# A change to a kernel

A Trainium2 kernel in raw Bass. Each change is traced through the code before it is run; then its result is given, and at the end why.

## The inputs

From the reference program:

~~~python
kernel_name = 'mk_metaformer_d4_conv_nchw512_r4_a529e8'
~~~

The reference program's inputs, by name, type and shape:

~~~text
x: float32 [4, 128, 16, 16]
L0_conv_w_top: float32 [16, 128, 1, 1]
L0_conv_b_top: float32 [16]
L0_conv_w_center: float32 [16, 128, 1, 1]
L0_conv_b_center: float32 [16]
L0_conv_w_bottom: float32 [128, 128, 3, 3]
L0_conv_b_bottom: float32 [128]
L0_conv_w_out: float32 [128, 128, 3, 3]
L0_conv_b_out: float32 [128]
L0_ffn_gate_w: float32 [1, 128, 8]
L0_ffn_experts: float32 [8, 128, 128]
L1_conv_K_w: float32 [49, 128]
L1_conv_K_b: float32 [49]
L1_conv_conv0_w: float32 [128, 128]
L1_conv_conv0_b: float32 [128]
L1_conv_ln_w: float32 [128, 7, 7]
L1_conv_ln_b: float32 [128, 7, 7]
L1_conv_conv1_w: float32 [128, 128]
L1_conv_conv1_b: float32 [128]
L1_ffn_Wg: float32 [128, 8]
L1_ffn_W1: float32 [8, 128, 512]
L1_ffn_W2: float32 [8, 512, 128]
L2_conv_w_offset: float32 [3, 1, 3]
L2_conv_w_deform: float32 [1, 1, 3]
L2_conv_b_deform: float32 [1]
L2_ffn_Wg: float32 [128, 8]
L2_ffn_W1: float32 [8, 128, 512]
L2_ffn_b1: float32 [8, 512]
L2_ffn_W2: float32 [8, 512, 128]
L2_ffn_b2: float32 [8, 128]
L3_conv_conv_w: float32 [128, 1, 1, 1]
L3_conv_scale: float32 [1]
L3_conv_wf: float32 [1]
L3_ffn_w1: float32 [8, 128, 256]
L3_ffn_b1: float32 [8, 256]
L3_ffn_w2: float32 [8, 256, 128]
L3_ffn_b2: float32 [8, 128]
L3_ffn_wg: float32 [128, 8]
L3_ffn_bg: float32 [8]
~~~

## The kernel

This version passes the check below. Parts that the changes do not touch are left out, as marked.

~~~python
from contextlib import ExitStack
import numpy as np
import concourse.bass as bass
from concourse import mybir
F32 = mybir.dt.float32
F32R = mybir.dt.float32r
BF16 = mybir.dt.bfloat16
ALU = mybir.AluOpType
ACT = mybir.ActivationFunctionType
AX = mybir.AxisListType
C = 128
B = 4
SIDE = 16
PIX = SIDE * SIDE
N = B * PIX
HALF = N // 2
TT = N // C
PAD = SIDE + 2
PAB = 16
E = 8
TOPK0 = N // B // E
KW = 7
KK = KW * KW
POOL_T = 5
TH = 0.01
SALIENCY_AREA = 56 * 56
BIG = 3.0e38
GRID = SIDE + KW // 2
FREQ = (GRID * GRID - 1) // 2
QF = -(-(1 + 3 * FREQ) // C)
PARAM = {}
for _name, _cols in [
    ("b_bottom", 1), ("b_out", 1), ("b_top", 1), ("b_center", 1), ("w_top", PAB), ("w_center", PAB),
    ("gate_w", E), ("K_w", KK), ("K_b", 1), ("conv0_w", C), ("conv0_b", 1), ("ln_w", KK), ("ln_b", KK),
    ("conv1_w", C), ("conv1_b", C), ("Wg1", E), ("w_offset", 9), ("w_deform", 3), ("b_deform", 1),
    ("Wg2", E), ("L2_b1", E * 4), ("L2_b2", E), ("conv_w", C), ("scale", 1), ("wf", 1),
    ("wg3", E), ("bg3", E), ("L3_b1", E * 2), ("L3_b2", E),
]:
    PARAM[_name] = (sum(c for _, c in PARAM.values()), _cols)
PARAM_COLS = sum(c for _, c in PARAM.values())
CONST = {}
for _name, _cols in [("center", C), ("mean", C), ("eps6", 1), ("eps5", 1), ("ident", C), ("ones", C),
                     ("minus_i", 1), ("shift", 3 * C), ("base", 3 * C)]:
    CONST[_name] = (sum(c for _, c in CONST.values()), _cols)
NORM_CONSTS = CONST["ident"][0]
CONST_COLS = sum(c for _, c in CONST.values())
UNITS = 2 * E
MOE = [
    dict(layer=1, ln=3, q=4, act="Silu", router="Wg1", b1=None, b2=None),
    dict(layer=2, ln=5, q=4, act="Gelu", router="Wg2", b1="L2_b1", b2="L2_b2"),
    dict(layer=3, ln=7, q=2, act="Relu", router="wg3", b1="L3_b1", b2="L3_b2"),
]
START_CLOCK = 7
STAGGERED = (1, 7)
LN_EPS = ["eps6", "eps5"] * 4
SIGNALS = [
    "x0_loaded", "x1_loaded", "params_loaded", "norm_consts_loaded", "consts_loaded", "wb_loaded", "wo_loaded", "we_loaded", "dft_loaded", "rows_stored", "scores0_in", "scores1_in",
    "moe1_loaded", "moe2_loaded", "moe3_loaded", "stored",
    "borders_zero", "quiet_zero", "wb_split", "wo_split", "we_split", "pool_step",
    "centered", "squared", "variance", "log_var", "rstd", "normed", "norm_hi", "norm_lo",
    "dve_step",
    "proj_done", "top_ready", "center_ready", "scores_done", "score_max", "max_turned", "max_diag", "max_spread",
    "neg_max", "exp_done", "exp_summed", "exp_recip",
    "bottom_done", "bottom_biased", "bottom_turned", "bottom_ready", "mixed", "mix_added", "mix_hi", "mix_lo",
    "out_conv_done", "x1_ready",
    "gates_done", "expert_out", "expert_kept", "sink_in", "sink_sum", "plan_turned", "plan_ready",
    "gate_ready", "gated", "gated_sum", "pool_gated", "pool_sum",
    "picked", "picked_turned", "combined", "combined_turned", "x2_ready",
    "keys_done", "key_max", "key_exp", "key_diag", "key_turned", "key_ready", "img_turned", "img_ready_act", "img_ready_dve",
    "filt_done", "filt_in", "filt0_done", "stat_in", "stat_sum", "filt_rstd_ln", "filt_rstd", "filt_act", "filt1_done", "filt1_ready",
    "img_freq", "img_freq_kept", "filt_freq", "freq_mult", "img_back", "x3_ready",
    "pooled_in", "offset_done", "pos_ready", "dist_done", "hat_ready", "deform_done", "deform_exp", "x5_ready",
    "alpha_in", "one_added", "sal_done", "sal_rectified", "sal_ready", "sal_sig", "x7_ready",
    "logits_done", "exp_in", "exp_out", "routed", "route_turned", "rows_ready",
    "w1_split", "w2_high", "w2_split", "hidden_sums", "bias_kept", "hidden", "hidden_hi_act", "hidden_hi_dve", "hidden_lo", "part_sums", "scaled",
    "state_added",
]
def metaformer(nc, dram, out):
    ctx = ExitStack()
    with ctx:
        def sb(name, shape, dt=F32, scope=ctx):
            return scope.enter_context(nc.sbuf_tensor(name, shape, dt))
        s = {name: ctx.enter_context(nc.semaphore(name)) for name in SIGNALS}
        x = sb("x", [C, N])
        xn = sb("xn", [C, N])
        xh = sb("xh", [C, N], F32R)
        xl = sb("xl", [C, N], F32R)
        sq = sb("sq", [C, N])
        rstd = sb("rstd", [C, N])
        par = sb("par", [C, PARAM_COLS])
        cst = sb("cst", [C, CONST_COLS])
        quiet = sb("quiet", [C, 512], BF16)
        wa = sb("wa", [C, E, 1024])
        wb = sb("wb", [C, E, 1024])
        dft_x = sb("dft_x", [C, 2, QF * C])
        dft_k = sb("dft_k", [KK, QF * C])
        dft_o = sb("dft_o", [C, QF, PIX])
        shiftw = sb("shiftw", [C, 3, C])
        small = sb("small", [C, 1024])
        ps = ctx.enter_context(nc.psum_tensor("ps", [C, 8, 512], F32))
        with ExitStack() as scope:
            xp = sb("xp", [C, B, PAD, PAD], scope=scope)
            xph = sb("xph", [C, B, PAD, PAD], F32R, scope)
            xpl = sb("xpl", [C, B, PAD, PAD], F32R, scope)
            yp = sb("yp", [C, B, PAD, PAD], scope=scope)
            w33 = sb("w33", [C, 2, 9 * C], scope=scope)
            w33h = sb("w33h", [C, 2, 9 * C], F32R, scope)
            w33l = sb("w33l", [C, 2, 9 * C], F32R, scope)
            expo = sb("expo", [C, B, 2, PIX], scope=scope)
# ... lines 110 to 130 left out
        with ExitStack() as scope:
            hid = sb("hid", [C, 2, 4, 512], scope=scope)
            hidh = sb("hidh", [C, 2, 4, 512], F32R, scope)
            hidl = sb("hidl", [C, 2, 4, 512], F32R, scope)
            rows = sb("rows", [E, N], scope=scope)
            scores_all = sb("scores_all", [C, 2, N], scope=scope)
            wst_h = sb("wst_h", [C, 2, 1024], F32R, scope)
            wst_l = sb("wst_l", [C, 2, 1024], F32R, scope)
        parts = rstd
        at = [0]
        def piece(cols, rows=C):
            at[0] += cols
            assert at[0] <= 1024
            return small[0:rows, at[0] - cols:at[0]]
# ... lines 145 to 153 left out
        def p(name, rows=C):
            at0, cols = PARAM[name]
            return par[0:rows, at0:at0 + cols]
        def k(name, rows=C):
            at0, cols = CONST[name]
            return cst[0:rows, at0:at0 + cols]
        ident = k("ident")
        def half(t, h):
            return t[:, h * HALF:(h + 1) * HALF]
        def bank(n, rows=C, cols=512, first=0):
            return ps[0:rows, n, first:first + cols]
        def f32(t):
            return t.bitcast(F32)
        def tiles(t):
            return t.rearrange("p (t e) -> p t e", e=E)
        def over(t, n):
            return t.unsqueeze(2).to_broadcast([t.shape[0], t.shape[1], n])
        def again(t, n):
            return t.unsqueeze(1).to_broadcast([t.shape[0], n, t.shape[1]])
        def inside(t, b):
            return t[:, b, 1:1 + SIDE, 1:1 + SIDE]
        def x_ready(eng, version, h):
            if version == 0:
                eng.wait_ge(s[f"x{h}_loaded"], 16)
            elif version in (4, 6, 8):
                eng.wait_ge(s["state_added"], UNITS * (version // 2 - 1) - 1 + h)
            else:
                eng.wait_ge(s[f"x{version}_ready"], h + 1)
        def wait_count(eng, name, value):
            if not isinstance(value, int) or value > 0:
                eng.wait_ge(s[name], value)
        CHUNKS = [sum(MOE[j]["q"] for j in range(m)) * UNITS for m in range(3)]
        block = ctx.enter_context(nc.Block())
        @block.sync
        def _(sp):
            def load_scores(m, e, q):
                sp.dma_start(scores_all[:, q, :], dram["rows"][m, bass.ds(e, 1), :].to_broadcast([C, N])).then_inc(s[f"scores{q}_in"], 16)
            def spread_scores(m):
                sp.wait_ge(s["rows_ready"], 2 * m + 2)
                sp.dma_start(dram["rows"][m], rows[:]).then_inc(s["rows_stored"], 16)
                sp.wait_ge(s["rows_stored"], 16 * (m + 1))
                for q in range(2):
                    wait_count(sp, "scaled", UNITS * m + 2 * (q - 1))
                    load_scores(m, q, q)
                with sp.Fori(0, E // 2 - 1) as i:
                    for q in range(2):
                        sp.wait_ge(s["scaled"], i * 4 + (UNITS * m + 2 * (q + 1)))
                        load_scores(m, i * 2 + (q + 2), q)
            sp.dma_start(cst[:, 0:NORM_CONSTS], dram["consts"][:, 0:NORM_CONSTS]).then_inc(s["norm_consts_loaded"], 16)
            for h in range(2):
                sp.dma_start(half(x, h).rearrange("p (b n) -> p b n", b=2),
                             dram["x"][2 * h:2 * h + 2].rearrange("b c n -> c b n")).then_inc(s[f"x{h}_loaded"], 16)
            sp.dma_start(par[:], dram["params"]).then_inc(s["params_loaded"], 16)
            sp.dma_start(w33[:, 0], dram["w_bottom"]).then_inc(s["wb_loaded"], 16)
            sp.dma_start(cst[:, NORM_CONSTS:], dram["consts"][:, NORM_CONSTS:]).then_inc(s["consts_loaded"], 16)
            sp.dma_start(w33[:, 1], dram["w_out"]).then_inc(s["wo_loaded"], 16)
            sp.dma_start(we[:], dram["w_experts"]).then_inc(s["we_loaded"], 16)
            sp.dma_start(wa[:], dram["moe1"]).then_inc(s["moe1_loaded"], 16)
            sp.dma_start(dft_x[:], dram["dft_x"]).then_inc(s["dft_loaded"], 16)
            sp.dma_start(dft_k[:], dram["dft_k"]).then_inc(s["dft_loaded"], 16)
            sp.dma_start(dft_o[:], dram["dft_o"]).then_inc(s["dft_loaded"], 16)
            sp.wait_ge(s["x2_ready"], 2)
            sp.dma_start(wb[:], dram["moe2"]).then_inc(s["moe2_loaded"], 16)
            spread_scores(0)
            sp.wait_ge(s["w2_split"], E)
            sp.dma_start(wa[:, :, 0:512], dram["moe3"]).then_inc(s["moe3_loaded"], 16)
            spread_scores(1)
            spread_scores(2)
            for h in range(2):
                x_ready(sp, 8, h)
                sp.dma_start(out[2 * h:2 * h + 2].rearrange("b c n -> c b n"),
                             half(x, h).rearrange("p (b n) -> p b n", b=2)).then_inc(s["stored"], 16)
            sp.wait_ge(s["stored"], 32)
        @block.gpsimd
        def _(pool):
# ... lines 229 to 231 left out
            def split(hi, lo, src, done, n):
                pool.tensor_copy(hi, src).then_inc(s["pool_step"], 1)
                pool.wait_ge(s["pool_step"], n)
                pool.tensor_tensor(lo, src, f32(hi), ALU.subtract).then_inc(done, 1)
# ... lines 236 to 253 left out
            for m, spec in enumerate(MOE):
                src = wb if spec["layer"] == 2 else wa
                unit0 = UNITS * m
                if m == 0:
                    x_ready(pool, 2, 1)
                pool.wait_ge(s[f"moe{spec['layer']}_loaded"], 16)
                def split_half(e, q, first, done):
                    at0, at1 = first * spec["q"] * C, (first + 1) * spec["q"] * C
                    pool.tensor_copy(wst_h[:, q, at0:at1], src[:, e, at0:at1])
                    pool.drain()
                    pool.tensor_tensor(wst_l[:, q, at0:at1], src[:, e, at0:at1], f32(wst_h[:, q, at0:at1]),
                                       ALU.subtract).then_inc(s[done], 1)
                def split_first(e, q):
                    wait_count(pool, "hidden_sums", e * (2 * spec["q"]) + (CHUNKS[m] - 2 * spec["q"]))
                    split_half(e, q, 0, "w1_split")
                def split_second(e, q, high_by_act=False):
                    if high_by_act:
                        at0, at1 = spec["q"] * C, 2 * spec["q"] * C
                        pool.tensor_tensor(wst_l[:, q, at0:at1], src[:, e, at0:at1], f32(wst_h[:, q, at0:at1]),
                                           ALU.subtract).then_inc(s["w2_split"], 1)
                        return
                    wait_count(pool, "part_sums", e * 2 + (unit0 - 2))
                    split_half(e, q, 1, "w2_split")
                def add_parts(e, halves=(0, 1), high_by_act=False):
                    for h in halves:
                        if high_by_act and h == 1:
                            pool.wait_ge(s["w2_high"], e + 1)
                        pool.wait_ge(s["scaled"], e * 2 + (unit0 + h + 1))
                        pool.tensor_tensor(half(x, h), half(x, h), half(parts, h), ALU.add).then_inc(s["state_added"], 1)
                for q in range(2):
                    split_first(q, q)
                    split_second(q, q)
                with pool.Fori(0, E // 2 - 1) as i:
                    for q in range(2):
                        split_first(i * 2 + (q + 2), q)
                        add_parts(i * 2 + q, high_by_act=spec["layer"] == 3)
                        split_second(i * 2 + (q + 2), q, spec["layer"] == 3)
                add_parts(E - 2)
                add_parts(E - 1, halves=(0,))
        @block.tensor
        def _(pe):
            def mm3(o, wh, wl, xhi, xlo, start=True, stop=True):
                pe.matmul(o, wh, xhi, start=start, stop=False)
                pe.matmul(o, wl, xhi, start=False, stop=False)
                return pe.matmul(o, wh, xlo, start=False, stop=stop)
            def center(n, h):
                x_ready(pe, n, h)
                pe.matmul(bank(h), k("center"), half(x, h), start=True, stop=True).then_inc(s["centered"], 1)
            def variance(n, h):
                pe.wait_ge(s["squared"], 2 * n + h + 1)
                pe.matmul(bank(2 + h), k("mean"), half(sq, h), start=True, stop=True).then_inc(s["variance"], 1)
            def norm(n):
                if n in STAGGERED:
                    for h in range(2):
                        if (n, h) != (1, 0):
                            center(n, h)
                            variance(n, h)
                else:
                    for h in range(2):
                        center(n, h)
                    for h in range(2):
                        variance(n, h)
            def keep_clock(n, b):
                for _ in range(n):
                    pe.matmul(bank(b), quiet[:, 0:C], quiet[:], start=True, stop=True)
            pe.wait_ge(s["quiet_zero"], 1)
            keep_clock(START_CLOCK, 7)
            pe.wait_ge(s["norm_consts_loaded"], 16)
            norm(0)
            pe.wait_ge(s["params_loaded"], 16)
            for h in range(2):
                pe.wait_ge(s["normed"], h + 1)
                window = xp[:, 2 * h:2 * h + 2, 1:1 + SIDE, 1:1 + SIDE]
                for w, b0 in (("w_top", 0), ("w_center", 2)):
                    pe.matmul(bank(b0 + h, PAB), p(w), window, start=True, stop=True).then_inc(s["proj_done"], 1)
            def conv33(which, hi, lo, hi_done, lo_done, n0, done, halves=(0, 1), between={}):
                for h in halves:
                    pe.wait_ge(hi_done, n0 + h + 1)
                    pe.wait_ge(lo_done, n0 + h + 1)
                    for t in range(9):
# ... lines 334 to 337 left out
                        wl = w33l[:, which, t * C:(t + 1) * C]
                        win = (slice(None), slice(2 * h, 2 * h + 2), slice(dy, dy + SIDE), slice(dx, dx + SIDE))
                        last = mm3(bank(4 + h), wh, wl, hi[win], lo[win], start=(t == 0), stop=(t == 8))
                    last.then_inc(done, 1)
            def scores(b):
                pe.wait_ge(s["top_ready"], b // 2 + 1)
                pe.wait_ge(s["center_ready"], b // 2 + 1)
                if b == 0:
                    pe.wait_ge(s["top_ready"], 2)
                    pe.wait_ge(s["center_ready"], 2)
                for j in range(2):
                    last = pe.matmul(bank(b, cols=PIX, first=j * PIX), top[:, b * PIX + j * C:b * PIX + (j + 1) * C],
                                     cen[:, b * PIX:(b + 1) * PIX], start=True, stop=True)
                last.then_inc(s["scores_done"], 1)
            def turn_max():
                pe.wait_ge(s["consts_loaded"], 16)
                pe.wait_ge(s["score_max"], B)
                pe.transpose(bank(6, B, C), mx, ident).then_inc(s["max_turned"], 1)
            def spread_max():
                pe.wait_ge(s["max_diag"], 1)
                pe.matmul(bank(6, cols=B, first=256), k("ones", B), mxd, start=True, stop=True).then_inc(s["max_spread"], 1)
            pe.wait_ge(s["wb_split"], 1)
            conv33(0, xph, xpl, s["norm_hi"], s["norm_lo"], 0, s["bottom_done"],
                   between={**{(0, 3 + b): lambda b=b: scores(b) for b in range(B)}, (1, 0): turn_max, (1, 1): spread_max})
            pe.wait_ge(s["neg_max"], 1)
            for t in range(TT):
                if t % 4 == 0:
                    pe.wait_ge(s["bottom_biased"], t // 4 + 1)
                last = pe.transpose(bank(6 + t // 4, cols=C, first=t % 4 * C), bot[:, t * C:(t + 1) * C], ident)
                if t % 4 == 3:
                    last.then_inc(s["bottom_turned"], 1)
# ... lines 369 to 371 left out
            for b in range(B):
                for par_ in range(2):
                    for j in range(2):
                        last = pe.matmul(bank(6 + b // 2, cols=C, first=(b % 2) * PIX + par_ * C),
                                         expo[:, b, j, par_::2], bot_t[:, 2 * b + j, :], start=(j == 0), stop=(j == 1))
                last.then_inc(s["mixed"], 1)
            def gates(h):
                pe.wait_ge(s["normed"], 3 + h)
                if h == 0:
                    pe.wait_ge(s["x1_ready"], 1)
                for t in range(4 * h, 4 * h + 4):
                    last = pe.matmul(bank(4, cols=E, first=t * E), xn[:, t * C:(t + 1) * C], p("gate_w"), start=True, stop=True)
                return last
            pe.wait_ge(s["wo_split"], 1)
# ... lines 386 to 395 left out
            def expert_rows(n):
                t, g = divmod(n, 2)
                if n >= 4:
                    pe.wait_ge(s["expert_kept"], n - 3)
                o = bank(ring[n % 4])
                cols, ecols = slice(t * C, (t + 1) * C), slice(g * 512, (g + 1) * 512)
                pe.matmul(o, xh[:, cols], weh[:, ecols], start=True, stop=False)
                pe.matmul(o, xh[:, cols], wel[:, ecols], start=False, stop=False)
                pe.matmul(o, xl[:, cols], weh[:, ecols], start=False, stop=True).then_inc(s["expert_out"], 1)
# ... lines 405 to 414 left out
            for e in range(E):
                if e == E - 1:
                    pe.wait_ge(s["picked"], 1)
                    for t in range(TT):
                        last = pe.transpose(bank(4, cols=E, first=64 + t * E), picked[:, t * C:(t + 1) * C], ident[0:E, 0:E])
                    last.then_inc(s["picked_turned"], 1)
                pe.wait_ge(s["gated"], e + 1)
# ... lines 422 to 425 left out
            for t in range(TT):
                if t % 4 == 0:
                    pe.wait_ge(s["combined"], 1 + t // 2)
                last = pe.transpose(bank(6 + t // 4, cols=C, first=t % 4 * C), sq[:, t * C:(t + 1) * C], ident)
                if t % 4 == 3:
                    last.then_inc(s["combined_turned"], 1)
# ... lines 432 to 436 left out
            for t in range(TT):
                last = pe.transpose(bank(6 + t // 4, cols=C, first=t % 4 * C), xn[:, t * C:(t + 1) * C], ident)
                if t % 4 == 3:
                    last.then_inc(s["img_turned"], 1)
            def img_pieces(*numbers):
                for n in numbers:
                    q, j = divmod(n, 2)
                    if n == 8:
                        pe.wait_ge(s["img_freq_kept"], 1)
                    ins = pe.matmul(bank(q % 4), dft_x[:, j, q * C:(q + 1) * C],
                                    img_t.rearrange("p (b j) c -> p j b c", j=2)[:, j], start=(j == 0), stop=(j == 1))
                    if j == 1:
                        ins.then_inc(s["img_freq"], 1)
            keep_clock(3, 3)
            pe.wait_ge(s["img_ready_act"], 1)
# ... lines 452 to 455 left out
            for t in range(TT):
                last = pe.matmul(bank(4, cols=KK, first=t * KK), keye[:, t * C:(t + 1) * C], key_d[:, t // 2, :],
                                 start=True, stop=True)
            last.then_inc(s["key_turned"], 1)
            img_pieces(1)
            pe.wait_ge(s["key_ready"], 1)
            for b in range(B):
                for j in range(2):
                    last = pe.matmul(bank(5, cols=KK, first=b * KK), img_t[:, 2 * b + j, :], key_t[:, 2 * b + j, :],
                                     start=(j == 0), stop=(j == 1))
            last.then_inc(s["filt_done"], 1)
# ... lines 467 to 470 left out
            for i, numbers in enumerate([(3,), (4, 5)]):
                img_pieces(*numbers)
                pe.wait_ge(s["stat_in"], i + 1)
                pe.matmul(bank(7, cols=B, first=B * i), k("ones"), st, start=True, stop=True).then_inc(s["stat_sum"], 1)
            img_pieces(6, 7)
            pe.wait_ge(s["filt_act"], 1)
# ... lines 477 to 482 left out
            def filt_freq(q):
                if q >= 3:
                    pe.wait_ge(s["freq_mult"], q - 2)
                pe.matmul(bank(fring[q % 3]), dft_k[:, q * C:(q + 1) * C], filt_t[:], start=True, stop=True).then_inc(s["filt_freq"], 1)
            filt_freq(0)
            filt_freq(1)
            pe.wait_ge(s["img_freq_kept"], QF)
            for q in range(QF):
                if q + 2 < QF:
                    filt_freq(q + 2)
                pe.wait_ge(s["freq_mult"], q + 1)
                for b in range(B):
                    last = pe.matmul(bank(b, cols=PIX), prod_f[:, q, b * C:(b + 1) * C], dft_o[:, q, :],
                                     start=(q == 0), stop=(q == QF - 1))
                    if q == QF - 1 and b % 2:
                        last.then_inc(s["img_back"], 1)
            def mixture(m):
                spec = MOE[m]
                q_n, n = spec["q"], spec["ln"]
                sets = 4 // q_n
                norm(n)
                keep_clock(5, 7)
                for h in range(2):
                    pe.wait_ge(s["normed"], 2 * n + h + 1)
                    for t in range(4 * h, 4 * h + 4):
                        last = pe.matmul(bank(4, cols=E, first=t * E), xn[:, t * C:(t + 1) * C], p(spec["router"]),
                                         start=True, stop=True)
                last.then_inc(s["logits_done"], 1)
                def front(e, h, q, peeled=False):
                    if h == 0:
                        pe.wait_ge(s["w1_split"], e + (E * m + 1))
                    for f in range(q_n):
                        if not peeled and (sets == 1 or not isinstance(e, int) or e > 0):
                            wait_count(pe, "hidden", e * (2 * q_n) + (CHUNKS[m] + q_n * (h - sets) + f + 1))
                        mm3(bank(h % sets * q_n + f), wst_h[:, q, f * C:(f + 1) * C], wst_l[:, q, f * C:(f + 1) * C],
                            half(xh, h), half(xl, h)).then_inc(s["hidden_sums"], 1)
                def back(e, h, q):
                    wait_count(pe, "scaled", e * 2 + (UNITS * m + h - (3 if m else 1)))
                    if h == 0:
                        pe.wait_ge(s["w2_split"], e + (E * m + 1))
                    for f in range(q_n):
                        pe.wait_ge(s["hidden_lo"], e * (2 * q_n) + (CHUNKS[m] + q_n * h + f + 1))
                        first = (q_n + f) * C
                        last = mm3(bank(6 - 2 * q + h), wst_h[:, q, first:first + C], wst_l[:, q, first:first + C],
                                   hidh[:, h, f, :], hidl[:, h, f, :], start=(f == 0), stop=(f == q_n - 1))
                    last.then_inc(s["part_sums"], 1)
                def expert(e, q):
                    front(e, 1, q)
                    back(e, 0, q)
                    front(e + 1, 0, 1 - q)
                    back(e, 1, q)
                pe.wait_ge(s["norm_hi"], 4 + 2 * m + 1)
                pe.wait_ge(s["norm_lo"], 4 + 2 * m + 1)
                front(0, 0, 0, peeled=True)
                pe.wait_ge(s["norm_hi"], 4 + 2 * m + 2)
                pe.wait_ge(s["norm_lo"], 4 + 2 * m + 2)
                front(0, 1, 0)
                pe.wait_ge(s["routed"], m + 1)
                for t in range(TT):
                    last = pe.transpose(bank(4 + t // 4, E, C, t % 4 * C), wgt[:, t * E:(t + 1) * E], ident)
                    if t % 4 == 3:
                        last.then_inc(s["route_turned"], 1)
                back(0, 0, 0)
                front(1, 0, 1)
                pe.wait_ge(s["rows_ready"], 2 * m + 2)
                back(0, 1, 0)
                with pe.Fori(0, E // 2 - 1) as i:
                    for q in range(2):
                        expert(i * 2 + (1 + q), 1 - q)
                front(E - 1, 1, 1)
                back(E - 1, 0, 1)
                back(E - 1, 1, 1)
            mixture(0)
            norm(4)
            keep_clock(10, 7)
            for b in range(B):
                if b % 2 == 0:
                    pe.wait_ge(s["pooled_in"], b // 2 + 1)
                    if b:
                        pe.wait_ge(s["normed"], 10)
                pe.matmul(bank(b if b in (0, 3) else 7 - b, cols=3 * C), spread[:, b, :], shiftw.rearrange("p k i -> p (k i)"),
                          start=True, stop=True).then_inc(s["offset_done"], 1)
            for b in range(B):
                keep_clock(3, 7)
                pe.wait_ge(s["hat_ready"], b + 1)
                for j in range(3):
                    last = pe.matmul(bank(2 - b // 2, cols=1, first=b), hat[:, 3 * b + j, :], wpool[:, 3 * b + j:3 * b + j + 1],
                                     start=(j == 0), stop=(j == 2))
                if b % 2:
                    last.then_inc(s["deform_done"], 1)
            keep_clock(3, 7)
            mixture(1)
            norm(6)
            keep_clock(10, 7)
            for b in range(B):
                if b == 2:
                    keep_clock(1, 7)
                if b % 2 == 0:
                    pe.wait_ge(s["alpha_in"], b // 2 + 1)
                last = pe.matmul(bank(b // 2, cols=PIX, first=b % 2 * PIX), spread[:, b, :],
                                 xn[:, b * PIX:(b + 1) * PIX], start=True, stop=True)
                if b % 2:
                    last.then_inc(s["sal_done"], 1)
            keep_clock(4, 7)
            mixture(2)
        @block.scalar
        def _(act):
            def norm(n, split=None):
                if n == 0:
                    act.wait_ge(s["norm_consts_loaded"], 16)
                if n in (0, 4, 6):
                    act.preload_act_table_set("natural_log_exp_and_others")
                def square(h):
                    act.wait_ge(s["centered"], 2 * n + h + 1)
                    act.activation(half(sq, h), bank(h), ACT.Square).then_inc(s["squared"], 1)
                def inverse_root(h, between=None):
                    act.wait_ge(s["variance"], 2 * n + h + 1)
                    act.activation(half(rstd, h), bank(2 + h), ACT.Ln, bias=k(LN_EPS[n])).then_inc(s["log_var"], 1)
                    if between:
                        between()
                    act.wait_ge(s["log_var"], 2 * n + h + 1)
                    act.activation(half(rstd, h), half(rstd, h), ACT.Exp, scale=-0.5).then_inc(s["rstd"], 1)
                def high_part(h):
                    if split is not None:
                        act.wait_ge(s["normed"], 2 * n + h + 1)
                        act.activation(half(xh, h), half(xn, h), ACT.Copy).then_inc(s["norm_hi"], 1)
                if n == 1:
                    for h in range(2):
                        square(h)
                        inverse_root(h)
                        high_part(h)
                elif n in STAGGERED:
                    square(0)
                    if n == 7:
                        act.preload_act_table_set("natural_log_exp_and_others")
                    inverse_root(0, between=lambda: square(1))
                    high_part(0)
                    inverse_root(1)
                    high_part(1)
                else:
                    for work in (square, inverse_root, high_part):
                        for h in range(2):
                            work(h)
# ... lines 626 to 633 left out
            def bottom_bias(h):
                act.wait_ge(s["bottom_done"], h + 1)
                act.activation(half(bot, h), bank(4 + h), ACT.Identity, bias=p("b_bottom")).then_inc(s["bottom_biased"], 1)
# ... lines 637 to 667 left out
            for q in range(QF):
                act.wait_ge(s["img_freq"], q + 1)
                act.activation(img_f[:, q, :], bank(q % 4), ACT.Copy).then_inc(s["img_freq_kept"], 1)
                if q == 2:
                    act.wait_ge(s["stat_sum"], 2)
                    act.activation(st, bank(7, cols=B, first=B), ACT.Ln, bias=k("eps5"), scale=1.0 / (C * KK)).then_inc(s["filt_rstd_ln"], 1)
                    act.wait_ge(s["filt_rstd_ln"], 1)
                    act.activation(st, st, ACT.Exp, scale=-0.5).then_inc(s["filt_rstd"], 1)
            def mixture(m):
                spec = MOE[m]
                q_n, n = spec["q"], spec["ln"]
                func = {"Silu": ACT.Silu, "Gelu": ACT.Gelu, "Relu": ACT.Relu}[spec["act"]]
                norm(n, split=1)
                def route_exp():
                    act.wait_ge(s["exp_in"], m + 1)
                    act.activation(ew, lg2, ACT.Exp).then_inc(s["exp_out"], 1)
                if spec["act"] != "Relu":
                    route_exp()
                def hidden(e, h, after_first=None):
                    if spec["b1"] and h == 0:
                        act.wait_ge(s["hidden"], e * (2 * q_n) + CHUNKS[m])
                        act.activation(bias1[:, 0:q_n], p(spec["b1"]).rearrange("p (e f) -> p e f", f=q_n)[:, e, :],
                                       ACT.Copy).then_inc(s["bias_kept"], 1)
                        act.wait_ge(s["bias_kept"], e + (E * (m - 1) + 1))
                    wait_count(act, "part_sums", e * 2 + (UNITS * m + h - 1))
                    for f in range(q_n):
                        chunk = e * (2 * q_n) + (CHUNKS[m] + q_n * h + f + 1)
                        act.wait_ge(s["hidden_sums"], chunk)
                        bias = 0.0
                        if spec["b1"]:
                            bias = bias1[:, f:f + 1]
                        act.activation(hid[:, h, f, :], bank(h % (4 // q_n) * q_n + f), func, bias=bias).then_inc(s["hidden"], 1)
                        if f == 0 and after_first:
                            after_first()
                        if f % 2 == 0:
                            act.wait_ge(s["hidden"], chunk)
                            act.activation(hidh[:, h, f, :], hid[:, h, f, :], ACT.Copy).then_inc(s["hidden_hi_act"], 1)
                hidden(0, 0, after_first=route_exp if spec["act"] == "Relu" else None)
                hidden(0, 1)
                if spec["layer"] == 3:
                    for h in range(2):
                        act.wait_ge(s["route_turned"], 2 * m + h + 1)
                        act.activation(half(rows, h), bank(4 + h, E), ACT.Copy).then_inc(s["rows_ready"], 1)
                def second_high(e, q):
                    at0, at1 = q_n * C, 2 * q_n * C
                    act.wait_ge(s["part_sums"], e * 2 + (UNITS * m - 2))
                    act.activation(wst_h[:, q, at0:at1], wa[:, e, at0:at1], ACT.Copy).then_inc(s["w2_high"], 1)
                with act.Fori(0, E // 2 - 1) as i:
                    for q in range(2):
                        for h in range(2):
                            hidden(i * 2 + (1 + q), h)
                        if spec["layer"] == 3:
                            second_high(i * 2 + (2 + q), q)
                for h in range(2):
                    hidden(E - 1, h)
            mixture(0)
            norm(4)
            def gate_exp(h):
                act.wait_ge(s["deform_done"], h + 1)
                act.activation(gate4[:, 2 * h:2 * h + 2], bank(2 - h, cols=2, first=2 * h), ACT.Exp, bias=neg_b,
                               scale=-1.0).then_inc(s["deform_exp"], 1)
            for b in range(B):
# ... lines 730 to 747 left out
        def _(dve):
            steps = [0]
            def step(ins):
                steps[0] += 1
                ins.then_inc(s["dve_step"], 1)
                dve.wait_ge(s["dve_step"], steps[0])
            def norm(n, split=None):
                if n in STAGGERED:
                    for h in range(2):
                        norm_half(n, h)
                        norm_low(n, h, split)
                    return
                for h in range(2):
                    norm_half(n, h)
                if split is not None:
                    for h in range(2):
                        norm_low(n, h, split)
            def norm_half(n, h):
                dve.wait_ge(s["rstd"], 2 * n + h + 1)
                if n == 0:
                    dve.wait_ge(s["borders_zero"], 1)
                    dve.tensor_tensor(xp[:, 2 * h:2 * h + 2, 1:1 + SIDE, 1:1 + SIDE],
                                      bank(h).rearrange("p (b y x) -> p b y x", b=2, y=SIDE),
                                      half(rstd, h).rearrange("p (b y x) -> p b y x", b=2, y=SIDE),
                                      ALU.mult).then_inc(s["normed"], 1)
                else:
                    dve.tensor_tensor(half(xn, h), bank(h), half(rstd, h), ALU.mult).then_inc(s["normed"], 1)
            def norm_low(n, h, split):
                dve.wait_ge(s["norm_hi"], split + h + 1)
                dve.wait_ge(s["normed"], 2 * n + h + 1)
                dve.tensor_tensor(half(xl, h), half(xn, h), f32(half(xh, h)), ALU.subtract).then_inc(s["norm_lo"], 1)
# ... lines 779 to 794 left out
            dve.wait_ge(s["max_spread"], 1)
            dve.tensor_copy(nmx, bank(6, cols=B, first=256)).then_inc(s["neg_max"], 1)
            dve.wait_ge(s["consts_loaded"], 16)
            dve.wait_ge(s["params_loaded"], 16)
# ... lines 799 to 815 left out
            for b in range(B):
                dve.wait_ge(s["mixed"], b // 2 * 2 + 2)
                dve.scalar_tensor_tensor(inside(yp, b), bank(6 + b // 2, cols=PIX, first=b % 2 * PIX).rearrange("p (y x) -> p y x", y=SIDE),
                                         rs[:, b:b + 1], inside(xp, b), ALU.mult, ALU.add).then_inc(s["mix_added"], 1)
                if b % 2:
# ... lines 821 to 860 left out
            dve.wait_ge(s["picked_turned"], 1)
            step(dve.tensor_scalar(pick_w, bank(4, cols=64, first=64), 0.0, None, ALU.is_lt))
            step(dve.tensor_reduce(cnt, tiles(pick_w), AX.X, ALU.add))
            step(dve.tensor_tensor(pick_w, pick_w, share, ALU.mult))
# ... lines 865 to 880 left out
            for h in range(2):
                ims = slice(2 * h, 2 * h + 2)
                dve.wait_ge(s["keys_done"], h + 1)
                step(dve.tensor_reduce(kmx[:, ims], bank(4 + h, KK).rearrange("p (b n) -> p b n", b=2), AX.X, ALU.max))
# ... lines 885 to 895 left out
            def flat(t):
                return t.rearrange("p b k -> p (b k)")
# ... lines 898 to 922 left out
            def mixture(m):
                spec = MOE[m]
                q_n, n = spec["q"], spec["ln"]
                def front(e, h, chunks=range(q_n)):
                    for f in chunks:
                        pair = e * q_n + (CHUNKS[m] // 2 + (q_n * h + f) // 2 + 1)
                        if f % 2 == 1:
                            dve.wait_ge(s["hidden"], e * (2 * q_n) + (CHUNKS[m] + q_n * h + f + 1))
                            dve.tensor_copy(hidh[:, h, f, :], hid[:, h, f, :]).then_inc(s["hidden_hi_dve"], 1)
                            dve.wait_ge(s["hidden_hi_dve"], pair)
                        else:
                            dve.wait_ge(s["hidden_hi_act"], pair)
                        dve.tensor_tensor(hidl[:, h, f, :], hid[:, h, f, :], f32(hidh[:, h, f, :]),
                                          ALU.subtract).then_inc(s["hidden_lo"], 1)
                norm(n, split=4 + 2 * m)
                dve.wait_ge(s["logits_done"], m + 1)
                if spec["layer"] == 3:
                    step(dve.tensor_tensor(tiles(lg), tiles(bank(4, cols=64)), again(p("bg3"), TT), ALU.add))
                else:
                    step(dve.tensor_copy(lg, bank(4, cols=64)))
                def largest():
                    for t in range(TT):
                        last = dve.max(tops[:, t * E:(t + 1) * E], lg[:, t * E:(t + 1) * E])
                        if t < TT - 1:
                            last.then_inc(s["dve_step"], 1)
                            steps[0] += 1
                    step(last)
                if spec["layer"] == 2:
                    step(dve.tensor_reduce(m8, tiles(lg), AX.X, ALU.max))
                else:
                    largest()
                first = m8 if spec["layer"] == 2 else tiles(tops)[:, :, 0]
                dve.tensor_tensor(tiles(lg2), tiles(lg), over(first, E), ALU.subtract).then_inc(s["exp_in"], 1)
                if spec["layer"] == 2:
                    dve.wait_ge(s["exp_out"], m + 1)
# ... lines 958 to 968 left out
                dve.wait_ge(s["exp_out"], m + 1)
                values = lg if spec["layer"] == 2 else ew
                step(dve.scalar_tensor_tensor(wgt, oh1, BIG, values, ALU.is_equal, ALU.mult))
                step(dve.tensor_reduce(r8, tiles(wgt), AX.X, ALU.add))
# ... lines 973 to 975 left out
                dve.tensor_tensor(tiles(wgt), tiles(wgt), over(r8b, E), ALU.mult).then_inc(s["routed"], 1)
                front(0, 0, range(q_n // 2))
                if spec["layer"] != 3:
                    for h in range(2):
                        dve.wait_ge(s["route_turned"], 2 * m + h + 1)
                        dve.tensor_copy(half(rows, h), bank(4 + h, E)).then_inc(s["rows_ready"], 1)
                front(0, 0, range(q_n // 2, q_n))
                def back(e, h, q, loads):
                    score = scores_all[:, q, :]
                    unit = e * 2 + (UNITS * m + h + 1)
                    dve.wait_ge(s["part_sums"], unit)
                    dve.wait_ge(s[f"scores{q}_in"], loads)
                    wait_count(dve, "state_added", e * 2 + (UNITS * m + h - 1))
                    if spec["b2"]:
                        dve.scalar_tensor_tensor(half(parts, h), bank(6 - 2 * q + h), p(spec["b2"])[:, bass.ds(e, 1)], half(score, h),
                                                 ALU.add, ALU.mult).then_inc(s["scaled"], 1)
                    else:
                        dve.tensor_tensor(half(parts, h), bank(6 - 2 * q + h), half(score, h), ALU.mult).then_inc(s["scaled"], 1)
                def expert(e, q, loads):
                    front(e, 1)
                    back(e, 0, q, loads)
                    front(e + 1, 0)
                    back(e, 1, q, loads)
                loads0 = 16 * (E // 2 * m + 1)
                front(0, 1)
                front(1, 0)
                back(0, 0, 0, loads0)
                back(0, 1, 0, loads0)
                with dve.Fori(0, E // 2 - 1) as i:
                    expert(i * 2 + 1, 1, i * 16 + loads0)
                    expert(i * 2 + 2, 0, i * 16 + (loads0 + 16))
                loads = 16 * (E // 2) * (m + 1)
                front(E - 1, 1)
                back(E - 1, 0, 1, loads)
                back(E - 1, 1, 1, loads)
                dve.wait_ge(s["scaled"], UNITS * (m + 1))
                dve.wait_ge(s["state_added"], UNITS * (m + 1) - 1)
                dve.tensor_tensor(half(x, 1), half(x, 1), half(parts, 1), ALU.add).then_inc(s["state_added"], 1)
            def norm_and_pool(n, h):
                norm_half(n, h)
                dve.wait_ge(s["normed"], 2 * n + h + 1)
                step(dve.tensor_reduce(pool4[:, 2 * h:2 * h + 2], half(xn, h).rearrange("p (b n) -> p b n", b=2), AX.X, ALU.add))
                return pool4[:, 2 * h:2 * h + 2], spread[:, 2 * h:2 * h + 2, :]
            mixture(0)
            for h in range(2):
                pooled, spread_h = norm_and_pool(4, h)
                step(dve.tensor_scalar(pooled, pooled, 1.0 / PIX, None, ALU.mult))
                dve.tensor_copy(spread_h, over(pooled, C)).then_inc(s["pooled_in"], 1)
                step(dve.tensor_tensor(wpool[:, 6 * h:6 * h + 6].rearrange("p (b k) -> p b k", b=2), over(pooled, 3),
                                       again(p("w_deform"), 2), ALU.mult))
            for b in range(B):
                dve.wait_ge(s["offset_done"], b + 1)
                seg = pos[:, 3 * b:3 * b + 3, :].rearrange("p a c -> p (a c)")
                step(dve.tensor_tensor(seg, bank(b if b in (0, 3) else 7 - b, cols=3 * C), k("base"), ALU.add))
                dve.tensor_scalar(seg, seg, 0.0, C - 1.0, ALU.max, ALU.min).then_inc(s["pos_ready"], 1)
            for h in range(2):
                dve.wait_ge(s["deform_exp"], h + 1)
                g = gate4[:, 2 * h:2 * h + 2]
                step(dve.tensor_scalar(g, g, 1.0, None, ALU.add))
                step(dve.reciprocal(g, g))
                for b in (2 * h, 2 * h + 1):
                    cols = slice(b * PIX, (b + 1) * PIX)
                    last = dve.scalar_tensor_tensor(x[:, cols], xn[:, cols], gate4[:, b:b + 1], x[:, cols], ALU.mult, ALU.add)
                last.then_inc(s["x5_ready"], 1)
            mixture(1)
            for h in range(2):
                pooled, spread_h = norm_and_pool(6, h)
                step(dve.tensor_scalar(pooled, pooled, 1.0 / SALIENCY_AREA, 1.0 / C, ALU.mult, ALU.mult))
                dve.tensor_tensor(spread_h, over(pooled, C), again(p("conv_w"), 2), ALU.mult).then_inc(s["alpha_in"], 1)
            for h in range(2):
                dve.wait_ge(s["sal_rectified"], h + 1)
# ... lines 1047 to 1052 left out
def constants():
    cols = {
        "center": np.eye(C) - 1.0 / C, "mean": np.full((C, C), 1.0 / C), "ident": np.eye(C), "ones": np.ones((C, C)),
        "shift": np.concatenate([np.eye(C, k=1 - d) for d in range(3)], 1),
        "base": np.broadcast_to((np.arange(C)[None, :] + np.arange(3)[:, None] - 1).reshape(-1), (C, 3 * C)),
        "minus_i": -np.arange(C)[:, None],
        "eps6": np.full((C, 1), 1e-6), "eps5": np.full((C, 1), 1e-5),
# ... lines 1060 to 1071 left out
    pad = QF * C - 1 - 3 * FREQ
    def rows(first, a, b, c):
        n = first.shape[0]
        return np.concatenate([first, a, b, c, np.zeros((n, pad))], 1)
    to_x = rows(np.ones((PIX, 1)), ar + ai, ar, ai)
    to_k = rows(np.ones((KK, 1)), br, bi - br, br + bi)
    re, im = 2 * ar, 2 * ai
    back = rows(np.ones((PIX, 1)), re + im, im, -re).T / GRID ** 2
    f32 = np.float32
    return {
        "consts": packed,
        "dft_x": np.ascontiguousarray(to_x.reshape(2, C, QF * C).transpose(1, 0, 2)).astype(f32),
        "dft_k": np.ascontiguousarray(to_k).astype(f32),
        "dft_o": np.ascontiguousarray(back.reshape(QF, C, PIX).transpose(1, 0, 2)).astype(f32),
    }
def laid_out(a):
    def col(v, rows=C):
        m = np.zeros((C, v.shape[-1] if v.ndim > 1 else 1), np.float32)
        m[:v.shape[0]] = v.reshape(v.shape[0], -1)
        return m
    def every(v):
        v = np.asarray(v).reshape(1, -1)
        return np.broadcast_to(v, (C, v.shape[1]))
# ... lines 1095 to 1109 left out
    def experts(w1, w2, q):
        return np.concatenate([w1.transpose(1, 0, 2), w2.reshape(E, q, C, C).transpose(2, 0, 1, 3).reshape(C, E, q * C)], 2)
# ... lines 1112 to 1121 left out
def kernel(**inputs):
# ... lines 1123 to 1127 left out
    for name, v in given.items():
        v = np.ascontiguousarray(v)
        arrays[f"in_{name}"] = v
        dram[name] = nc.dram_tensor(f"in_{name}", v.shape, mybir.dt.from_np(v.dtype), kind="ExternalInput").ap()
    dram["rows"] = nc.dram_tensor("rows_scratch", (len(MOE), E, N), F32, kind="Internal").ap()
    out = nc.dram_tensor("out_0", (B, C, PIX), F32, kind="ExternalOutput").ap()
# ... lines 1134 to 1137 left out
~~~

## The check

Each version is built for the chip and then run in the instruction-level simulator with its race detector on. The run must end, and the outputs must be finite and agree with the reference within bounds. A version can fail by a data race, a semaphore race, a deadlock, NaN or inf, wrong values, a read of memory that it has not written, or a refusal by the build. The simulator fills memory that was never written with NaN and refuses most reads of bytes that still belong to an earlier tile. The race detector takes semaphore waits and drains, with what follows from them, as order. Queue order serves between TensorE's matmuls and transposes, except in the row-tile case below; on another engine it does not order a compute instruction's write after an earlier compute instruction's read, whatever the distance. It also counts as data races, when nothing orders them, two engines on one PSUM bank and 32-partition quadrant, reads included; two matmuls from different row tiles of one tiling mode into one bank and quadrant; and two Pool instructions in which different Q7 cores both read or both write the same 16 partitions, the cores being counted from each operand's start partition. A wait on an engine's compute instruction covers its earlier compute instructions. Most reads of SBUF or PSUM bytes last written under another tensor's name are refused, padding included.

## Change 1, to the kernel above

~~~diff
--- before.py
+++ after.py
@@ -52,6 +52,7 @@
 ]
 START_CLOCK = 7
 STAGGERED = (1, 7)
+LAST_COLUMNS = (slice(0, HALF // 2), slice(HALF // 2, HALF))
 LN_EPS = ["eps6", "eps5"] * 4
 SIGNALS = [
     "x0_loaded", "x1_loaded", "params_loaded", "norm_consts_loaded", "consts_loaded", "wb_loaded", "wo_loaded", "we_loaded", "dft_loaded", "rows_stored", "scores0_in", "scores1_in",
@@ -73,7 +74,7 @@
     "alpha_in", "one_added", "sal_done", "sal_rectified", "sal_ready", "sal_sig", "x7_ready",
     "logits_done", "exp_in", "exp_out", "routed", "route_turned", "rows_ready",
     "w1_split", "w2_high", "w2_split", "hidden_sums", "bias_kept", "hidden", "hidden_hi_act", "hidden_hi_dve", "hidden_lo", "part_sums", "scaled",
-    "state_added",
+    "state_added", "last_sums", "last_scaled", "last_added",
 ]
 def metaformer(nc, dram, out):
     ctx = ExitStack()
@@ -289,7 +290,6 @@
                         add_parts(i * 2 + q, high_by_act=spec["layer"] == 3)
                         split_second(i * 2 + (q + 2), q, spec["layer"] == 3)
                 add_parts(E - 2)
-                add_parts(E - 1, halves=(0,))
         @block.tensor
         def _(pe):
             def mm3(o, wh, wl, xhi, xlo, start=True, stop=True):
@@ -516,16 +516,17 @@
                             wait_count(pe, "hidden", e * (2 * q_n) + (CHUNKS[m] + q_n * (h - sets) + f + 1))
                         mm3(bank(h % sets * q_n + f), wst_h[:, q, f * C:(f + 1) * C], wst_l[:, q, f * C:(f + 1) * C],
                             half(xh, h), half(xl, h)).then_inc(s["hidden_sums"], 1)
-                def back(e, h, q):
+                def back(e, h, q, columns=(slice(0, HALF),)):
                     wait_count(pe, "scaled", e * 2 + (UNITS * m + h - (3 if m else 1)))
                     if h == 0:
                         pe.wait_ge(s["w2_split"], e + (E * m + 1))
-                    for f in range(q_n):
-                        pe.wait_ge(s["hidden_lo"], e * (2 * q_n) + (CHUNKS[m] + q_n * h + f + 1))
-                        first = (q_n + f) * C
-                        last = mm3(bank(6 - 2 * q + h), wst_h[:, q, first:first + C], wst_l[:, q, first:first + C],
-                                   hidh[:, h, f, :], hidl[:, h, f, :], start=(f == 0), stop=(f == q_n - 1))
-                    last.then_inc(s["part_sums"], 1)
+                    for cols in columns:
+                        for f in range(q_n):
+                            pe.wait_ge(s["hidden_lo"], e * (2 * q_n) + (CHUNKS[m] + q_n * h + f + 1))
+                            first = (q_n + f) * C
+                            last = mm3(bank(6 - 2 * q + h)[:, cols], wst_h[:, q, first:first + C], wst_l[:, q, first:first + C],
+                                       hidh[:, h, f, cols], hidl[:, h, f, cols], start=(f == 0), stop=(f == q_n - 1))
+                        last.then_inc(s["part_sums" if cols is columns[-1] else "last_sums"], 1)
                 def expert(e, q):
                     front(e, 1, q)
                     back(e, 0, q)
@@ -551,7 +552,7 @@
                         expert(i * 2 + (1 + q), 1 - q)
                 front(E - 1, 1, 1)
                 back(E - 1, 0, 1)
-                back(E - 1, 1, 1)
+                back(E - 1, 1, 1, LAST_COLUMNS)
             mixture(0)
             norm(4)
             keep_clock(10, 7)
@@ -1007,10 +1008,29 @@
                 loads = 16 * (E // 2) * (m + 1)
                 front(E - 1, 1)
                 back(E - 1, 0, 1, loads)
-                back(E - 1, 1, 1, loads)
-                dve.wait_ge(s["scaled"], UNITS * (m + 1))
-                dve.wait_ge(s["state_added"], UNITS * (m + 1) - 1)
-                dve.tensor_tensor(half(x, 1), half(x, 1), half(parts, 1), ALU.add).then_inc(s["state_added"], 1)
+                dve.wait_ge(s["state_added"], UNITS * (m + 1) - 2)
+                dve.wait_ge(s["scaled"], UNITS * (m + 1) - 1)
+                dve.tensor_tensor(half(x, 0), half(x, 0), half(parts, 0), ALU.add).then_inc(s["state_added"], 1)
+                for cols in LAST_COLUMNS:
+                    last = cols is LAST_COLUMNS[-1]
+                    if last:
+                        dve.wait_ge(s["part_sums"], UNITS * (m + 1))
+                    else:
+                        dve.wait_ge(s["last_sums"], m + 1)
+                    sums, part = bank(6 - 2 + 1)[:, cols], half(parts, 1)[:, cols]
+                    weight, state = half(scores_all[:, 1, :], 1)[:, cols], half(x, 1)[:, cols]
+                    if spec["b2"]:
+                        ins = dve.scalar_tensor_tensor(part, sums, p(spec["b2"])[:, E - 1:E], weight, ALU.add, ALU.mult)
+                    else:
+                        ins = dve.tensor_tensor(part, sums, weight, ALU.mult)
+                    if last:
+                        ins.then_inc(s["scaled"], 1)
+                        dve.wait_ge(s["scaled"], UNITS * (m + 1))
+                        dve.wait_ge(s["last_added"], m + 1)
+                    else:
+                        ins.then_inc(s["last_scaled"], 1)
+                        dve.wait_ge(s["last_scaled"], m + 1)
+                    dve.tensor_tensor(state, state, part, ALU.add).then_inc(s["state_added" if last else "last_added"], 1)
             def norm_and_pool(n, h):
                 norm_half(n, h)
                 dve.wait_ge(s["normed"], 2 * n + h + 1)
~~~

### Trace

1. The diff, hunk by hunk.
 - `LAST_COLUMNS` is new: columns 0:256 and 256:512 of a 512-column half.
 - `SIGNALS` gains `last_sums`, `last_scaled` and `last_added`.
 - Pool loses `add_parts(E - 1, halves=(0,))`, which was one increment of `state_added` per mixture.
 - PE's `back` takes `columns` and slices its PSUM bank, `hidh` and `hidl`. It increments `last_sums` after every group but the last, and `part_sums` after the last.
 - The last PE call becomes `back(E - 1, 1, 1, LAST_COLUMNS)`.
 - DVE's tail drops `back(E - 1, 1, 1, loads)` and the single add. It now does the half 0 add itself, then two column pieces of scaling and adding for half 1.

2. Counts of `state_added`. With UNITS = 16 and m = 0, Pool's Fori runs 3 trips of 2 experts, giving e = 0..5 and 12 increments. `add_parts(E - 2)` brings the count to 14. DVE waits for `UNITS * (m + 1) - 2` = 14, adds half 0 and reaches 15; the last half 1 piece makes it 16. `x_ready` for version 4 wants `UNITS * (version // 2 - 1) - 1 + h`, which is 15 for h=0 and 16 for h=1. For m = 1 the figures are 30, 31 and 32, and for m = 2 they are 46, 47 and 48, which matches version 8. Could the two incrementers meet one wait in either order? DVE's 15th comes after its own wait for 14, and Pool's next increment needs `scaled` of 17 in the next mixture. DVE produces that only after its tail, so every value has one source.

3. Counts of `scaled`. Before the tail, `back(E - 1, 0, 1, loads)` is unit 15. DVE waits for `UNITS * (m + 1) - 1` = 15 before it reads `half(parts, 0)`, so the same-engine read-after-write has a semaphore. The last column piece takes the count to 16. Pool's removed call waited on `scaled` 15, and its `state_added` increment is now DVE's, so no waiter lacks its producer. SP's largest `scaled` wait within a mixture is i = 2, q = 1: 8 + 4 = 12, which is reached.

4. Is the x half 0 add ordered after Pool's earlier adds of the same bytes? Pool's add for e=6, h=0 is the 13th increment and h=1 is the 14th, both under the wait for 14. The same wait covers Pool's read of `half(parts, 1)` for e = 6 before DVE overwrites it in column pieces. Both reuses are ordered.

5. The scores operand. `half(scores_all[:, 1, :], 1)` needs the load for expert 7 into slot 1. The preceding `back(E - 1, 0, 1, loads)` waited on `scores1_in` for `loads` = 64 at m = 0, four loads of 16. SP issues slot 1 for e = 1, 3, 5, 7, which is four. The dropped `back` repeated that wait, and DVE keeps the knowledge of it.

6. Counts of the new semaphores. Each mixture has one non-last column group, so `last_sums` reaches m + 1, as do `last_scaled` and `last_added`. DVE waits for exactly m + 1 on each. In ordinary calls `columns` has one element, so `cols is columns[-1]` is true and `part_sums` keeps 16 per mixture. The identity test holds for `LAST_COLUMNS` too, because the loop yields the very tuple elements. No hang comes from here.

7. PE's operands. `bank(5)[:, cols]` is [128, 256] fp32 within one 2 KiB bank, and the moving operands `hidh[:, 1, f, cols]` are [128, 256]. The stationary parts are unchanged. Does the second group's `start=True` harm the first? It clears the `has_written` bits of the whole bank on those quadrants but no data, and the first group has issued its last matmul by then. The values stand.

8. DVE's operands. `p(spec["b2"])[:, E - 1:E]` is a [128, 1] pointer scalar from `par`. `sums` is the only PSUM tensor input, and `weight` is in SBUF. `part` and `state` start at partition 0. Each is legal.

9. Bank traffic of the last unit, with e = 7, h = 1, q = 1. The bank is `6 - 2 * q + h` = 5, and DVE's `bank(6 - 2 + 1)` is also 5. For m = 0, q_n = 4. PE issues 12 matmuls to bank 5 columns 0:256, and the last of them does `then_inc(s["last_sums"], 1)`. It then goes straight on with 12 matmuls to bank 5 columns 256:512, the last of which raises `part_sums` to 16. DVE on its side passes `dve.wait_ge(s["last_sums"], m + 1)` and issues `dve.tensor_tensor(part, sums, weight, ALU.mult)`, reading bank 5 columns 0:256.

10. Does anything keep PE's second group away from that read? The waits inside its loop are `pe.wait_ge(s["hidden_lo"], e * (2 * q_n) + (CHUNKS[m] + q_n * h + f + 1))`, with values 61 to 64 at m = 0. DVE made those increments in `front(E - 1, 1)`, before its tail. The first column group already met all four. The `scaled` and `w2_split` waits stand above the `for cols` loop, and the `scaled` value there, 14 + 1 - 1 = 14, predates the read. `last_scaled` is waited on by DVE alone. So PE can write bank 5 while DVE reads it.

11. Could the order hold the other way, with the read after the second group? DVE waits for `part_sums` 16 only on the last piece, after the first piece's read and add. `last_sums` covers only the first 12 matmuls. Neither direction has an edge.

12. Do disjoint columns excuse the pair? The Trainium skill's PSUM page says that a collision is by bank and 32-partition quadrant, and that disjoint columns of one bank still collide. Both accesses cover all 128 partitions, hence all four quadrants. The check names exactly this pairing as a data race.

13. Remaining places. For m = 1 and m = 2 the same bank 5 is used, with the same gap. Earlier pieces run as before, up to the end of mixture 0. DVE's first-piece add follows its `last_scaled` wait and touches x columns 512:768, whose last writer was Pool under `state_added` 14. The next norm's `center` at h = 1 waits for 16, after both pieces. The left-out lines of `mixture` concern routing and do not touch this tail.

14. Weighing. Counts, operands and values all close. The one fault is the unordered pair on PSUM bank 5 at the end of mixture 0: PE writing columns 256:512 against the DVE read of columns 0:256. It exists on every schedule, because no semaphore links the two, and in practice the read begins just as those matmuls run. The forecast is a data race by PSUM bank conflict.

Verdict before the run: it fails with a data race (chance of passing: 3 in 100).

### Result

The version failed with a data race.

~~~text
PsumBankConflict: PSUM bank conflict (core 0): DVE READ(ps) and the earlier PE WRITE(ps) both use PSUM bank 5, partitions 0-31, and nothing orders them: the earlier instruction is PE instruction #767 and engine DVE is only synchronized with PE instructions through #755.
Prior Instruction I-1389 :  PE Matmult out=[dt.float32@ps_set+2816:[[4096, 128], [1, 256]]] in=[dt.float32r@hidl_set+3840:[[4096, 128], [1, 256]], dt.float32r@wst_h_set+1920:[[2048, 128], [1, 128]]] start_tensor_calc=False stop_tensor_calc=True tile_size=(128, 128) tile_position=(0, 0)  update:S[part_sums]++1
Current Instruction I-3507 : DVE TensorTensor wait:S[last_sums]>=1 out=[dt.float32@rstd_set+512:[[1024, 128], [1, 256]]] in=[dt.float32@ps_set+2560:[[4096, 128], [1, 256]], dt.float32@scores_all_set+1536:[[2048, 128], [1, 256]]] op=AluOpType.mult  update:S[last_scaled]++1
~~~

## Trying a fix

Step 10 found it: PE #767 (`part_sums`) is the unordered bank 5 write, and DVE I-3507, synchronized through #755 (`last_sums`), reads. The second columns need another bank; bank 3 is free by `hidden_lo` and is rewritten only after `state_added` 16. A wait would serialize the pieces.

~~~diff
--- before.py
+++ after.py
@@ -525,5 +525,5 @@
                             pe.wait_ge(s["hidden_lo"], e * (2 * q_n) + (CHUNKS[m] + q_n * h + f + 1))
                             first = (q_n + f) * C
-                            last = mm3(bank(6 - 2 * q + h)[:, cols], wst_h[:, q, first:first + C], wst_l[:, q, first:first + C],
+                            last = mm3(bank(6 - 2 * q + h if cols is columns[0] else 3)[:, cols], wst_h[:, q, first:first + C], wst_l[:, q, first:first + C],
                                        hidh[:, h, f, cols], hidl[:, h, f, cols], start=(f == 0), stop=(f == q_n - 1))
                         last.then_inc(s["part_sums" if cols is columns[-1] else "last_sums"], 1)
@@ -1018,5 +1018,5 @@
                     else:
                         dve.wait_ge(s["last_sums"], m + 1)
-                    sums, part = bank(6 - 2 + 1)[:, cols], half(parts, 1)[:, cols]
+                    sums, part = bank(3 if last else 5)[:, cols], half(parts, 1)[:, cols]
                     weight, state = half(scores_all[:, 1, :], 1)[:, cols], half(x, 1)[:, cols]
                     if spec["b2"]:
~~~

The first piece stays in bank 5 and the second is written and read in bank 3. ACT's last bank 3 read precedes the final `hidden_lo` that the first group awaits. The next norm reaches bank 3 in `variance` at h = 1, after `center` waited for the last `state_added`. No count changes. The new risk is the reuse of bank 3 in the two-chunk mixture, where the same `hidden_lo` wait covers it, so a pass is likely. Chance of passing: 93 in 100.

The patched version passed the check.

The run confirms that the two pieces no longer meet in one bank, in the simulator only; the patched version was not run on a chip. The patch cures the fault: it adds no wait, keeps both pieces and their overlap, and gives up nothing that the change set out to do. The cause's "`state_added` 16" holds at m = 0; at m = 1 the count is 32, and after m = 2 no norm follows. The printed code shows no other place to mend.

## Why change 1 failed

The rule is that conflicts between two engines on PSUM go by bank and 32-partition quadrant, so disjoint columns do not help. It comes from the stated check and from the Trainium skill's PSUM page alike. Before the change, the unit's one `part_sums` increment came after its last matmul, and DVE read the bank only after waiting for it.

A chip would likely be harmed: by the PSUM page, overlap of a TensorE write and a VectorE read raises `PSUM_COLLISION` and can return wrong data (not run).

The trace in hindsight. Steps 9 to 12 decided it and hold. Recounted: `state_added` 14, 15, 16; `scaled` 15 and 16; score loads 64; `hidden_lo` 61 to 64; PE's `scaled` wait 14. The patched version settles the doubts of steps 2 to 6 and 8 about counts, score loads and operand forms as far as the simulator goes, since it keeps those lines apart from the second piece's bank. It does not test step 7's second `start=True` in one bank, because its two groups lie in banks 5 and 3; that point rests on the PSUM page's statement that the flag clears bits and not data. No deciding step rested on left-out lines.

To carry over. When a PSUM result is split into column pieces so that another engine can read the first early, check that the producer's next piece goes to another bank or to other 32-partition quadrants, or waits for that read. When a piece borrows a bank, check that bank's last reader and its next writer for every layer index.
